# A change to a kernel

A Trainium2 kernel in raw Bass for eight cores. Each change is traced through the code before it is run; then its result is given, and at the end why.

## The inputs

From the reference program:

~~~python
kernel_name = 'mk_seq_postln_d1_jaxref_1024_cd908d'
def setup_inputs(seed: int = 0):
    np.random.seed(seed)
    _w = jnp.asarray
    def _L0_attn_setup():
        import jax, jax.numpy as jnp
        import numpy as np
        DIM = 1024
        NUM_HEADS = 16
        HEAD_DIM = DIM // NUM_HEADS
        WINDOW = 256
        SCALE = HEAD_DIM ** (-0.5)
        key = jax.random.key(seed)
        ks = jax.random.split(key, 5)
        B, L = (4, 4096)
        x = jax.random.normal(ks[0], (B, L, DIM), dtype=jnp.float32)
        q_w = jax.random.normal(ks[1], (DIM, DIM), dtype=jnp.float32) * DIM ** (-0.5)
        kv_w = jax.random.normal(ks[2], (2 * HEAD_DIM, DIM), dtype=jnp.float32) * DIM ** (-0.5)
        proj_w = jax.random.normal(ks[3], (DIM, DIM), dtype=jnp.float32) * DIM ** (-0.5)
        proj_b = jax.random.normal(ks[4], (DIM,), dtype=jnp.float32) * 0.01
        return {'x': x, 'q_w': q_w, 'kv_w': kv_w, 'proj_w': proj_w, 'proj_b': proj_b}
    _L0_attn_in = _L0_attn_setup()
    def _L0_ffn_setup():
        import jax, jax.numpy as jnp
        import numpy as np
        DIM = 1024
        HIDDEN = 3072
        SCALE = 1.0 / 127.0
        def _dequant(w_int, dtype):
            return w_int.astype(dtype) * jnp.asarray(SCALE, dtype)
        key = jax.random.key(seed)
        k_x, k_g, k_u, k_d = jax.random.split(key, 4)
        x = jax.random.normal(k_x, (4, 2048, DIM), dtype=jnp.float32)
        w_gate = jax.random.randint(k_g, (HIDDEN, DIM), -127, 128, dtype=jnp.int32)
        w_up = jax.random.randint(k_u, (HIDDEN, DIM), -127, 128, dtype=jnp.int32)
        w_down = jax.random.randint(k_d, (DIM, HIDDEN), -127, 128, dtype=jnp.int32)
        return {'x': x, 'w_gate': w_gate, 'w_up': w_up, 'w_down': w_down}
    _L0_ffn_in = _L0_ffn_setup()
    _d = {
        "L0_attn_x": _L0_attn_in["x"],
        "L0_attn_q_w": _L0_attn_in["q_w"],
        "L0_attn_kv_w": _L0_attn_in["kv_w"],
        "L0_attn_proj_w": _L0_attn_in["proj_w"],
        "L0_attn_proj_b": _L0_attn_in["proj_b"],
        "L0_ffn_w_gate": _L0_ffn_in["w_gate"],
        "L0_ffn_w_up": _L0_ffn_in["w_up"],
        "L0_ffn_w_down": _L0_ffn_in["w_down"],
    }
    _x0 = _d["L0_attn_x"]
    _d["L0_attn_x"] = jax.random.normal(jax.random.fold_in(jax.random.key(seed), 1), (1, 16384, 1024), dtype=_x0.dtype)
    del _x0
    return _d
~~~

## The kernel

This version passes the check below. Parts that the changes do not touch are left out, as marked.

~~~python
import numpy as np
from contextlib import ExitStack
import concourse.bass as bass
import concourse.mybir as mybir
from concourse.bass_utils import run_bass_kernel_spmd
F32 = mybir.dt.float32
BF16 = mybir.dt.bfloat16
I8 = mybir.dt.int8
AF = mybir.ActivationFunctionType
ALU = mybir.AluOpType
AX = mybir.AxisListType
NCORES = 8
DM = 1024
DC = 8
HID = 3072
HC = 24
NH = 16
HD = 64
WIN = 256
T = 2048
CT = 512
NCK = T // CT
NTC = CT // 128
NPAIR = 8
NWGU = 4
NRB = 4
NX2 = 6
NTB = 3
NE = 3
NSUB = 6
KSUB = HC // NSUB
NU = 16
QSCALE = 0.125
FS = 1.0 / 127.0
EPS = 1e-5
RN = 1.0 / DM
HW = [(h, wt) for h in range(2) for wt in range(2)]
def unit(u):
    c, i = divmod(u, NU)
    return i % NPAIR, 2 * c + i // NPAIR
def proj_rb(c, t):
    return t if c == 0 else t % 2
def down_rb(c, t):
    return 2 + t % 2
def x2_slot(c, t):
    return (4 * c + t) % NX2
def make_order():
    order = []
    late = []
    clock = [0]
    qn = [0]
    pairs = [0]
    def put(*step):
        order.append(step)
    def later(n, f):
        late.append((clock[0] + n, f))
    def tick(n=1):
        clock[0] += n
        now = [f for (at, f) in late if at <= clock[0]]
        late[:] = [(at, f) for (at, f) in late if at > clock[0]]
        for f in now:
            f()
    def flush():
        while late:
            tick()
    def q_bank():
        qn[0] += 1
        return 5 + qn[0] % 2
    def next_pair():
        pairs[0] += 1
        return 2 * (pairs[0] % 2)
    def kv(c):
        put("KV", c, q_bank())
        later(1, lambda: put("VT", c))
    def q(c, j):
        put("Q", c, j, q_bank())
    class Attn:
        def __init__(self, c, banks):
            self.u0, self.banks, self.k, self.due = NU * c, banks, 0, None
        def done(self):
            return self.k >= NU + 3
        def slot(self):
            k, u = self.k, self.u0 + self.k
            self.k += 1
            sb = self.banks[k % len(self.banks)]
            if 0 <= k - 2 < NU:
                put("AT", u - 2)
            if k < NU:
                put("S", u, sb)
            if 0 <= k - 3 < NU:
                put("AV", u - 3)
            if k < NU:
                put("softmax", u, sb)
            if 0 <= k - 1 < NU:
                self.due = u - 1
        def settle(self):
            if self.due is not None:
                put("norm", self.due)
                self.due = None
    def proj(c, t, d_out=3, d_tr=5):
        put("proj", c, t, next_pair())
        later(d_out, lambda: put("out1", c, t))
        later(d_tr, lambda: put("x2T", c, t))
    def gu(c, m):
        pb = next_pair()
        put("G", c, m, pb)
        yield
        put("U", c, m, pb)
        nxt = c * HC + m + NWGU - 1
        if c * HC + m > 0 and nxt < NCK * HC:
            put("wgu", nxt)
        yield
    def down(c, t):
        pb = next_pair()
        def fin():
            put("out2", c, t)
            put("store", c, t)
        for s in range(NSUB):
            put("down", c, t, pb, s)
            if s == NSUB - 1:
                later(2, fin)
            yield s
    for gm in range(NWGU):
        put("wgu", gm)
    put("wd", 0)
    put("wd", 1)
    for t in range(NTC):
        put("x0", 0, t)
    pro = []
    for c in range(NCK):
        pro.append(lambda c=c: kv(c))
        for j in range(NPAIR):
            pro.append(lambda c=c, j=j: q(c, j))
    att = Attn(0, (0, 2))
    n_hold = 5
    head, hold = pro[:-n_hold], pro[-n_hold:]
    started = 0
    nxt = 2.0
    for i, f in enumerate(head):
        f()
        tick()
        if i == 16:
            for t in range(NTC):
                put("bias", 0, t)
        while not att.done() and i >= nxt:
            att.slot()
            att.settle()
            nxt += 1.6
        if att.k >= 12 and started < 2 and i >= 20:
            proj(0, started)
            tick()
            started += 1
    while not att.done():
        att.slot()
        att.settle()
    while started < NTC:
        proj(0, started)
        tick()
        started += 1
    for f in hold:
        f()
        tick()
    flush()
    put("wd", 2)
    def chunk(c):
        for m in range(HC):
            yield from gu(c, m)
            if m in (8, 10):
                put("x0", c + 1, (m - 8) // 2)
            if m in (12, 14):
                put("bias", c + 1, (m - 12) // 2)
            if m in (17, 20):
                yield from project(c + 1, 0 if m == 17 else 1)
        for t in range(NTC):
            yield from down(c, t)
            if t < 2:
                yield from project(c + 1, t + 2)
    def project(c, t):
        put("proj", c, t, next_pair())
        yield
        later(3, lambda: put("out1", c, t))
        later(4, lambda: between.append(("x2T", c, t)))
        if t < 2:
            later(4, lambda: put("x0", c, t + 2))
            later(9, lambda: put("bias", c, t + 2))
        yield
    between = []
    for c in range(NCK - 1):
        att = Attn(c + 1, (5,))
        for beat, _ in enumerate(chunk(c)):
            if beat % 3 == 0 and not att.done():
                att.slot()
            elif between and beat % 3 == 1:
                put(*between.pop(0))
            tick()
            if beat % 3 == 1:
                att.settle()
        assert att.done()
        flush()
        while between:
            put(*between.pop(0))
    c = NCK - 1
    for m in range(HC):
        for _ in gu(c, m):
            tick()
    for t in range(NTC - 1):
        for _ in down(c, t):
            tick()
    pb = next_pair()
    for n in range(2):
        for s in range(NSUB):
            put("downh", c, NTC - 1, pb, n, s)
            tick()
# ... lines 214 to 217 left out
def psum_of(step):
    kind = step[0]
    if kind in ("KV", "Q"):
        return (step[-1],)
    if kind in ("S", "proj"):
        return (step[-1], step[-1] + 1)
    if kind in ("G", "U"):
# ... lines 225 to 229 left out
    if kind in ("VT", "AT", "x2T"):
        return (7,)
    return (4,) if kind == "AV" else ()
def bank_turns(order):
    turn, used = {}, [0] * 8
    for step in order:
        for b in psum_of(step):
            turn[use_of(step), b] = used[b]
            used[b] += 1
    return turn
def use_of(step):
    kind = step[0]
    if kind in ("KV", "VT", "S", "AT", "AV"):
        return (kind, step[1])
    if kind in ("Q", "proj", "x2T"):
        return (kind, step[1], step[2])
    if kind in ("G", "U"):
        return ("GU", step[1], step[2])
    return ("down", step[1], step[2])
def build_program():
    nc = bass.Bass("TRN2", target_bir_lowering=False)
    xtm_d = nc.dram_tensor("xtm", [T, DM], F32, kind="ExternalInput").ap()
    xfc_d = nc.dram_tensor("xfc", [NCK, 128, DC, CT], F32, kind="ExternalInput").ap()
    wq_d = nc.dram_tensor("wq", [NPAIR, 128, DC * 128], F32, kind="ExternalInput").ap()
    wkv_d = nc.dram_tensor("wkv", [128, DC * 128], F32, kind="ExternalInput").ap()
    wp_d = nc.dram_tensor("wp", [128, DC, DM], F32, kind="ExternalInput").ap()
    brep_d = nc.dram_tensor("brep", [128, DM], F32, kind="ExternalInput").ap()
    wgu_d = nc.dram_tensor("wgu", [HC, 128, 2, DC * 128], I8, kind="ExternalInput").ap()
    wd_d = nc.dram_tensor("wd", [128, HC, DM], I8, kind="ExternalInput").ap()
    y_d = nc.dram_tensor("y", [T, DM], F32, kind="ExternalOutput").ap()
    order = make_order()
# ... lines 261 to 263 left out
    qbank = {use_of(s): s[-1] for s in order if s[0] in ("KV", "Q")}
    LASTP = next(s[1] for s in order if s[0] == "lastout")
    LASTD = ("down", NCK - 1, NTC - 1)
    with ExitStack() as ctx:
        sb = lambda name, shape, dt: ctx.enter_context(nc.sbuf_tensor(name, shape, dt))
        sem = lambda name: ctx.enter_context(nc.semaphore(name))
# ... lines 270 to 275 left out
        kr_sb = sb("krep", [128, T], BF16)
# ... lines 277 to 287 left out
        rr_sb = sb("rr", [128, 4, 4], F32)
        ln_sb = sb("ln", [128, 4, 4], F32)
        lt_sb = sb("lt", [128, 12], F32)
        psall = ctx.enter_context(nc.psum_tensor("ps", [128, 8, 512], F32))
        H_v = H_sb[:, :].rearrange("p (m t) -> p m t", m=HC)
        wq_v = H_sb[:, 0:NPAIR * DC * 128].rearrange(
            "p (j k f) -> p j k f", j=NPAIR, k=DC)
        X2_v = H_sb[:, NPAIR * DC * 128:HC * CT].rearrange("p (k t) -> p k t", k=DC)
        X3_v = wd_sb[:, 20:24, :].rearrange("p a (k t) -> p (a k) t", t=CT)
        wkv_sb = x2s_sb[:, 4, :].rearrange("p (k f) -> p k f", k=DC)
        vtmp_sb = x2s_sb[:, 5, 0:CT]
        x2d_sb = QO_sb[:, 0, 0:DM]
        def xbuf(b):
            return X_sb[:, b, :, :] if b < 2 else (X2_v if b == 2 else X3_v)
        def bank(i):
            return psall[:, i, :]
        def bank2(i):
            return psall[:, i:i + 2, :]
        def bankB(i):
            return psall[:, i, :].bitcast(BF16)
        full = [sem(f"full{b}") for b in range(8)]
        free = [sem(f"free{b}") for b in range(8)]
        s_ident, s_consts, s_pool = sem("ident"), sem("consts"), sem("pool")
        s_vtmp, s_khi = sem("vtmp"), sem("khi")
        s_max, s_recip, s_norm = sem("rowmax"), sem("recip"), sem("norm")
        s_tanh = sem("tanh")
        s_sq, s_rstd, s_out = sem("sq"), sem("rstd"), sem("out")
        s_last = sem("lastv")
        s_lastc = sem("lastc")
        d_x = [[sem("x0a"), sem("x0b")], [sem("x1")], [sem("x2")], [sem("x3")]]
        d_wkv = sem("dwkv")
        d_wq = [sem(f"dwq{j}") for j in range(NPAIR)]
        d_wp = [sem(f"dwp{h}") for h in range(2)]
        d_wd = [sem(f"dwd{h}") for h in range(3)]
        d_wgu = [sem(f"dwgu{q}") for q in range(NWGU)]
        d_x0 = [sem(f"dx0{r}") for r in range(NRB)]
        d_bias = [sem(f"dbias{r}") for r in range(NRB)]
        d_st = [sem(f"dst{r}") for r in range(NRB)]
        d_last = [sem(f"dlast{n}") for n in range(2)]
        def got(use, b):
            return turn[use, b] + 1
        def x0_loads(c, t):
            return sum(1 for s in order[:order.index(("x0", c, t)) + 1]
                       if s[0] == "x0" and proj_rb(s[1], s[2]) == proj_rb(c, t))
        def stores(c, t):
            return sum(1 for s in order[:order.index(("store", c, t))]
                       if s[0] == "store" and down_rb(s[1], s[2]) == down_rb(c, t)) \
                if (c, t) != LASTD[1:] else \
                sum(1 for s in order if s[0] == "store" and down_rb(s[1], s[2]) == down_rb(c, t))
        x0_n = {(c, t): x0_loads(c, t) for c in range(NCK) for t in range(NTC)}
        st_n = {(c, t): stores(c, t) for c in range(NCK) for t in range(NTC)}
        ln_n = {}
        for s in order:
            if s[0] == "proj" or (s[0] == "down" and s[4] == NSUB - 1):
                ln_n["LN1" if s[0] == "proj" else "LN2", s[1], s[2]] = len(ln_n)
        out_n = {}
        for s in order:
            if s[0] in ("out1", "out2"):
                out_n["LN1" if s[0] == "out1" else "LN2", s[1], s[2]] = len(out_n) + 1
        CONSTS = [0.0, 1.0, -0.5]
        for i, cv in enumerate(CONSTS):
            nc.const_aps.register(F32, float(cv), cpool[:, i:i + 1])
        neghalf = cpool[:, 2:3]
        def tensor_program(t):
            def claim(use, b):
                if turn[use, b] > 0:
                    t.wait_ge(free[b], turn[use, b])
            def group(out, pieces, done=None, tpos=None):
                last = None
                for i, (lhs, rhs) in enumerate(pieces):
                    last = t.matmul(out, lhs, rhs, start=i == 0,
                                    stop=i == len(pieces) - 1, tile_position=tpos)
                if done is not None:
                    last.then_inc(done, 1)
            t.wait_ge(s_ident, 1)
            for _ in range(56):
                t.matmul(bank(0)[:, 0:128], identB[:, :], identB[:, :],
                         start=True, stop=True)
            x_seen = set()
            def wait_x(c, part):
                if (c, part) not in x_seen:
                    x_seen.add((c, part))
                    t.wait_ge(d_x[c][part], 16)
            for step in order:
                kind = step[0]
                if kind == "KV":
                    _, c, b = step
                    if c == 0:
                        t.wait_ge(d_wkv, 16)
                    claim(("KV", c), b)
                    for k in range(DC):
                        if k % 4 == 0:
                            wait_x(c, k // 4 if c == 0 else 0)
                        mm = t.matmul(bank(b)[:, 0:CT], wkv_sb[:, k, :], xbuf(c)[:, k, :],
                                      start=k == 0, stop=k == DC - 1)
                    mm.then_inc(full[b], 1)
                elif kind == "VT":
                    c = step[1]
                    claim(("VT", c), 7)
                    if c == 0:
                        t.wait_ge(s_ident, 2)
                    t.wait_ge(s_vtmp, c + 1)
                    for i in range(4):
                        mm = t.transpose(bankB(7)[:, i * 64:(i + 1) * 64],
                                         vtmp_sb[64:128, i * 128:(i + 1) * 128],
                                         identB2[64:128, 0:64])
                    mm.then_inc(full[7], 1)
                elif kind == "Q":
                    _, c, j, b = step
                    if c == 0:
                        t.wait_ge(d_wq[j], 16)
                    claim(("Q", c, j), b)
                    group(bank(b)[:, 0:CT],
                          [(wq_v[:, j, k, :], xbuf(c)[:, k, :]) for k in range(DC)],
                          full[b])
                elif kind == "S":
                    _, u, b = step
                    j, w = unit(u)
                    c = w // 2
                    qb, kb = qbank["Q", c, j], qbank["KV", c]
                    claim(("S", u), b)
                    claim(("S", u), b + 1)
                    if u < NU:
                        t.wait_ge(free[qb], got(("Q", c, j), qb))
                    if u % NU == 0:
                        if c > 0:
                            for jj in range(6, 8):
                                t.wait_ge(free[qbank["Q", c, jj]],
                                          got(("Q", c, jj), qbank["Q", c, jj]))
                        t.wait_ge(free[kb], got(("KV", c), kb))
                    for wt in range(2):
                        for h in range(2):
# ... lines 420 to 425 left out
                            if wt == 1:
                                mm.then_inc(full[b + h], 1)
                elif kind == "AT":
                    u = step[1]
                    claim(("AT", u), 7)
                    t.wait_ge(s_norm, u + 1)
                    for h in range(2):
                        for cc in range(2):
                            for wt in range(2):
                                off = h * 512 + cc * 256 + wt * 128
                                mm = t.transpose(
                                    bankB(7)[:, off:off + 128],
                                    e_sb[:, u % NE, 2 * h + wt, cc * 128:(cc + 1) * 128],
                                    identB[:, :])
                    mm.then_inc(full[7], 1)
                elif kind == "AV":
                    u = step[1]
                    j, w = unit(u)
                    claim(("AV", u), 4)
                    t.wait_ge(free[7], got(("AT", u), 7))
                    if u % NU in (0, NPAIR):
                        t.wait_ge(free[7], got(("VT", w // 2), 7))
                    half = u % 2
                    for cc in range(2):
                        for h in range(2):
                            mm = t.matmul(
                                bank(4)[h * 64:(h + 1) * 64, half * 256:(half + 1) * 256],
                                vt_sb[:, 2 * w + cc, :], at_sb[:, u % 2, 2 * h + cc, :],
                                start=cc == 0, stop=cc == 1, tile_position=(0, h * 64))
                    mm.then_inc(full[4], 1)
                elif kind == "proj":
                    _, c, ti, b = step
                    use = ("proj", c, ti)
                    if c == 0 and ti == 0:
                        t.wait_ge(d_wp[0], 16)
                        t.wait_ge(d_wp[1], 16)
                    claim(use, b)
                    claim(use, b + 1)
                    t.wait_ge(free[4], got(("AV", NU * c + NPAIR * (ti // 2) + NPAIR - 1), 4))
                    tok = slice(c * CT + ti * 128, c * CT + (ti + 1) * 128)
                    for k in range(DC):
                        for n in range(2):
# ... lines 468 to 470 left out
                            if k == DC - 1:
                                mm.then_inc(full[b + n], 1)
                elif kind == "x2T":
                    _, c, ti = step
                    claim(("x2T", c, ti), 7)
                    t.wait_ge(s_out, out_n["LN1", c, ti])
                    for k in range(DC):
                        mm = t.transpose(bankB(7)[:, k * 128:(k + 1) * 128],
                                         x2s_sb[:, x2_slot(c, ti), k * 128:(k + 1) * 128],
                                         identB[:, :])
                    mm.then_inc(full[7], 1)
                elif kind in ("G", "U"):
                    _, c, m, b = step
                    gm = c * HC + m
                    a = 0 if kind == "G" else 1
                    if m == 0 and a == 0:
                        t.wait_ge(free[7], got(("x2T", c, NTC - 1), 7))
                    if a == 0:
                        t.wait_ge(d_wgu[gm % NWGU], 16 * (gm // NWGU + 1))
# ... lines 490 to 494 left out
                elif kind == "down":
# ... lines 496 to 501 left out
                    if ti == 0:
                        if c == 0 and s in (0, 2, 4):
                            t.wait_ge(d_wd[s // 2], 16)
                        hb = pair["GU", c, ks[-1]] + 1
                        t.wait_ge(free[hb], got(("GU", c, ks[-1]), hb))
                        hb = pair["GU", c, ks[-2]] + 1
                        t.wait_ge(free[hb], got(("GU", c, ks[-2]), hb))
                    for k in ks:
                        for n in range(2):
# ... lines 511 to 514 left out
                            if k == HC - 1:
                                mm.then_inc(full[b + n], 1)
                elif kind == "downh":
                    _, c, ti, b, n, s = step
# ... lines 519 to 525 left out
                    if s == NSUB - 1:
                        mm.then_inc(full[b + n], 1)
        def vector_program(v):
            lt = lambda i: lt_sb[:, i:i + 1]
            def ln_head(name, c, ti, b, use, rb, other, scale):
                n = ln_n[name, c, ti]
                st = ln_sb[:, n % 4, :]
                r = rb_sb[:, rb, :]
                v.wait_ge(full[b + 1], got(use, b + 1))
                v.scalar_tensor_tensor(
                    r.rearrange("p (a w) -> p a w", a=2), bank2(b), scale,
                    other.rearrange("p (a w) -> p a w", a=2),
                    ALU.mult, ALU.add, accum_out=st[:, 0:1]).then_inc(free[b], 1)
                v.wait_ge(free[b], got(use, b))
                v.tensor_scalar_mul(st[:, 1:2], st[:, 0:1], -RN).then_inc(free[b + 1], 1)
            def ln_tail(name, c, ti, rb, dst):
                n = ln_n[name, c, ti]
                st = ln_sb[:, n % 4, :]
                v.wait_ge(s_rstd, n + 1)
                v.tensor_scalar(dst, rb_sb[:, rb, :], st[:, 1:2], st[:, 3:4],
                                ALU.add, ALU.mult).then_inc(s_out, 1)
            for step in order:
                kind = step[0]
                if kind == "KV":
                    _, c, b = step
                    cs = slice(c * CT, (c + 1) * CT)
                    v.wait_ge(full[b], got(("KV", c), b))
                    v.tensor_copy(vtmp_sb[64:128, :],
                                  bank(b)[64:128, :]).then_inc(s_vtmp, 1)
                    v.wait_ge(s_khi, c + 1)
                    v.tensor_copy(kr_sb[0:64, cs], bank(b)[0:64, :]).then_inc(free[b], 1)
                elif kind == "VT":
                    c = step[1]
                    v.wait_ge(full[7], got(("VT", c), 7))
                    v.tensor_copy(
                        vt_sb[:, 4 * c:4 * c + 4, :],
                        bankB(7)[:, 0:256].rearrange("p (c d) -> p c d", c=4)
                    ).then_inc(free[7], 1)
                elif kind == "Q" and step[2] % 2 == 1:
                    _, c, j, b = step
                    v.wait_ge(full[b], got(("Q", c, j), b))
                    v.tensor_scalar_mul(QO_sb[:, j, c * CT:(c + 1) * CT],
                                        bank(b)[:, 0:CT], QSCALE).then_inc(free[b], 1)
                elif kind == "softmax":
                    _, u, b = step
                    v.wait_ge(full[b + 1], got(("S", u), b + 1))
                    v.tensor_reduce(
                        nm_sb[:, u % 4, :],
                        bank2(b).rearrange("p a (t u) -> p (a t) u", t=2),
                        AX.X, ALU.max, negate=True).then_inc(s_max, 1)
                elif kind == "norm":
                    u = step[1]
                    b = sbank[u] + 1
                    v.wait_ge(free[b], got(("S", u), b))
                    v.reciprocal(rr_sb[:, u % 4, :],
                                 sums_sb[:, u % 4, :]).then_inc(s_recip, 1)
                    v.wait_ge(s_recip, u + 1)
                    for x in range(4):
                        mul = v.tensor_scalar_mul(e_sb[:, u % NE, x, :],
                                                  e_sb[:, u % NE, x, :],
                                                  rr_sb[:, u % 4, x:x + 1])
                    mul.then_inc(s_norm, 1)
                elif kind == "AT":
                    u = step[1]
                    v.wait_ge(full[7], got(("AT", u), 7))
                    v.tensor_copy(
                        at_sb[:, u % 2, :, :],
                        bankB(7)[:, 0:1024].rearrange("p (x w) -> p x w", x=4)
                    ).then_inc(free[7], 1)
                elif kind == "proj":
                    _, c, ti, b = step
                    v.wait_ge(d_bias[proj_rb(c, ti)], 16 * x0_n[c, ti])
                    ln_head("LN1", c, ti, b, ("proj", c, ti), proj_rb(c, ti),
                            rb_sb[:, proj_rb(c, ti), :], 1.0)
                elif kind == "out1":
                    _, c, ti = step
                    ln_tail("LN1", c, ti, proj_rb(c, ti), x2s_sb[:, x2_slot(c, ti), :])
                elif kind == "x2T":
                    _, c, ti = step
                    v.wait_ge(full[7], got(("x2T", c, ti), 7))
                    v.tensor_copy(
                        xbuf((c + 1) % 2)[:, :, ti * 128:(ti + 1) * 128],
                        bankB(7)[:, 0:1024].rearrange("p (k w) -> p k w", k=DC)
                    ).then_inc(free[7], 1)
                elif kind == "U":
                    _, c, m, b = step
# ... lines 612 to 614 left out
                    v.scalar_tensor_tensor(
                        tb_sb[:, gm % NTB, :], tb_sb[:, gm % NTB, :], 1.0,
                        bank(b)[:, 0:CT], ALU.add, ALU.mult).then_inc(free[b], 1)
                    v.wait_ge(full[b + 1], got(use, b + 1))
                    v.wait_ge(free[b], got(use, b))
                    v.scalar_tensor_tensor(
                        H_v[:, m, :], tb_sb[:, gm % NTB, :], 0.5 * FS * FS,
                        bank(b + 1)[:, 0:CT], ALU.mult, ALU.mult).then_inc(free[b + 1], 1)
                elif kind == "down" and step[4] == NSUB - 1:
                    _, c, ti, b, _ = step
# ... lines 625 to 631 left out
                elif kind == "lasth":
# ... lines 633 to 635 left out
                    if n == 0:
                        v.wait_ge(d_st[down_rb(c, ti)], 16 * st_n[c, ti])
                    v.wait_ge(full[b + n], got(LASTD, b + n))
                    v.scalar_tensor_tensor(
                        rb_sb[:, down_rb(c, ti), half], bank(b + n), FS,
# ... lines 641 to 666 left out
        def scalar_program(s):
            lt = lambda i: lt_sb[:, i:i + 1]
            s.wait_ge(s_consts, 1)
            s.activation(cpool[:, 4:5], cpool[:, 0:1], AF.Exp)
            def square(name, c, ti, rb):
                n = ln_n[name, c, ti]
                st = ln_sb[:, n % 4, :]
                use = ("proj" if name == "LN1" else "down", c, ti)
                b = pair[use] + 1
                s.wait_ge(free[b], got(use, b))
                old = 4 * c + ti - NX2
                if name == "LN1" and old >= 0:
                    s.wait_ge(s_sq, ln_n["LN2", old // 4, old % 4] + 1)
                s.activation(x2s_sb[:, x2_slot(c, ti), :], rb_sb[:, rb, :], AF.Square,
                             bias=st[:, 1:2], accum_out=st[:, 2:3]).then_inc(s_sq, 1)
            for step in order:
                kind = step[0]
                if kind == "KV":
                    _, c, b = step
                    s.wait_ge(s_vtmp, c + 1)
                    s.activation(kr_sb[64:128, c * CT:(c + 1) * CT], bank(b)[0:64, :],
                                 AF.Copy).then_inc(s_khi, 1)
                elif kind == "Q" and step[2] % 2 == 0:
                    _, c, j, b = step
                    s.wait_ge(full[b], got(("Q", c, j), b))
                    s.activation(QO_sb[:, j, c * CT:(c + 1) * CT], bank(b)[:, 0:CT],
                                 AF.Copy, scale=QSCALE).then_inc(free[b], 1)
                elif kind == "softmax":
                    _, u, b = step
                    s.wait_ge(s_max, u + 1)
                    for x, (h, wt) in enumerate(HW):
                        ex = s.activation(
                            e_sb[:, u % NE, x, :], bank(b + h)[:, wt * 256:(wt + 1) * 256],
                            AF.Exp, bias=nm_sb[:, u % 4, x:x + 1],
                            accum_out=sums_sb[:, u % 4, x:x + 1])
                        if wt == 1:
                            ex.then_inc(free[b + h], 1)
                elif kind == "AV":
                    u = step[1]
                    j, w = unit(u)
                    half = u % 2
                    s.wait_ge(full[4], got(("AV", u), 4))
                    s.activation(QO_sb[:, j, w * 256:(w + 1) * 256],
                                 bank(4)[:, half * 256:(half + 1) * 256],
                                 AF.Copy).then_inc(free[4], 1)
                elif kind == "proj":
                    _, c, ti, b = step
                    square("LN1", c, ti, proj_rb(c, ti))
                elif kind == "down" and step[4] == NSUB - 1:
                    square("LN2", step[1], step[2], down_rb(step[1], step[2]))
                elif kind == "G":
                    _, c, m, b = step
                    gm = c * HC + m
                    s.wait_ge(full[b], got(("GU", c, m), b))
                    s.activation(tb_sb[:, gm % NTB, :], bank(b)[:, 0:CT], AF.Tanh,
                                 scale=0.5 * FS).then_inc(s_tanh, 1)
                elif kind == "lasth":
                    n = step[2]
                    half = slice(n * 512, (n + 1) * 512)
                    s.wait_ge(s_last, 2 + n)
                    s.activation(x2d_sb[:, half], rb_sb[:, down_rb(*LASTD[1:]), half],
                                 AF.Square, bias=lt(2),
                                 accum_out=lt(3 + n)).then_inc(s_lastc, 1)
                    if n == 0:
                        s.activation(cpool[:, 4:5], cpool[:, 1:2], AF.Sqrt)
                elif kind == "lastout":
                    s.wait_ge(s_last, 8)
                    s.activation(lt(9), lt(8), AF.Sqrt, scale=RN,
                                 bias=lt(7)).then_inc(s_lastc, 1)
                    _, c, ti = LASTD
                    row0 = c * CT + ti * 128
# ... lines 738 to 740 left out
        def gpsimd_program(g):
            g.dma_start(X_sb[:, 0, 0:4, :], xfc_d[0, :, 0:4, :]).then_inc(d_x[0][0], 16)
            g.dma_start(wkv_sb, wkv_d.rearrange("p (k f) -> p k f", k=DC)).then_inc(d_wkv, 16)
            g.dma_start(X_sb[:, 0, 4:8, :], xfc_d[0, :, 4:8, :]).then_inc(d_x[0][1], 16)
            for i, cv in enumerate(CONSTS):
                last = g.memset(cpool[:, i:i + 1], float(cv))
# ... lines 747 to 757 left out
            for j in range(NPAIR):
                g.dma_start(wq_v[:, j, :, :],
                            wq_d[j, :, :].rearrange("p (k f) -> p k f", k=DC)
                            ).then_inc(d_wq[j], 16)
            g.dma_start(X_sb[:, 1, :, :], xfc_d[1, :, :, :]).then_inc(d_x[1][0], 16)
            g.dma_start(X2_v, xfc_d[2, :, :, :]).then_inc(d_x[2][0], 16)
            for h in range(2):
                g.dma_start(wp_sb[:, 4 * h:4 * h + 4, :],
                            wp_d[:, 4 * h:4 * h + 4, :]).then_inc(d_wp[h], 16)
            g.dma_start(X3_v, xfc_d[3, :, :, :]).then_inc(d_x[3][0], 16)
            def rstd(name, c, ti):
                n = ln_n[name, c, ti]
                st = ln_sb[:, n % 4, :]
                g.wait_ge(s_sq, n + 1)
                g.tensor_scalar(st[:, 2:3], st[:, 2:3], RN, EPS,
                                ALU.mult, ALU.add).then_inc(s_pool, 1)
                g.wait_ge(s_pool, 3 + n)
                g.tensor_tensor(st[:, 3:4], st[:, 2:3], neghalf, ALU.pow).then_inc(s_rstd, 1)
            for step in order:
                kind = step[0]
                if kind == "wgu":
                    gm = step[1]
                    if gm >= NWGU:
                        old = ("GU", (gm - NWGU) // HC, (gm - NWGU) % HC)
                        b = pair[old] + 1
                        g.wait_ge(full[b], got(old, b))
                    g.dma_start(wgu_sb[:, gm % NWGU, :, :, :],
                                wgu_d[gm % HC, :, :, :].rearrange("p a (k f) -> p a k f", k=DC)
                                ).then_inc(d_wgu[gm % NWGU], 16)
                elif kind == "wd":
                    h = step[1]
                    if h == 2:
                        b = qbank["Q", 3, 7]
                        g.wait_ge(full[b], got(("Q", 3, 7), b))
                    g.dma_start(wd_sb[:, 8 * h:8 * h + 8, :],
                                wd_d[:, 8 * h:8 * h + 8, :]).then_inc(d_wd[h], 16)
                elif kind == "bias":
                    _, c, ti = step
                    rb = proj_rb(c, ti)
                    g.wait_ge(d_x0[rb], 16 * x0_n[c, ti])
                    g.dma_start(rb_sb[:, rb, :], brep_d[:, :],
                                accum_op=ALU.add).then_inc(d_bias[rb], 16)
                elif kind == "proj":
                    rstd("LN1", step[1], step[2])
                elif kind == "down" and step[4] == NSUB - 1:
                    rstd("LN2", step[1], step[2])
        def sync_program(y):
            for step in order:
                kind = step[0]
                if kind == "x0":
                    _, c, ti = step
                    row0 = c * CT + ti * 128
                    if c == 0 and ti == 0:
                        y.wait_ge(d_wp[1], 16)
                    elif c > 0:
                        before = [s for s in order[:order.index(step)] if s[0] == "x0"
                                  and proj_rb(s[1], s[2]) == proj_rb(c, ti)][-1]
                        y.wait_ge(s_out, out_n["LN1", before[1], before[2]])
                    y.dma_start(rb_sb[:, proj_rb(c, ti), :],
                                xtm_d[row0:row0 + 128, :]).then_inc(d_x0[proj_rb(c, ti)], 16)
                elif kind == "store":
                    _, c, ti = step
                    row0 = c * CT + ti * 128
                    y.wait_ge(s_out, out_n["LN2", c, ti])
                    y.dma_start(y_d[row0:row0 + 128, :],
                                rb_sb[:, down_rb(c, ti), :]).then_inc(d_st[down_rb(c, ti)], 16)
# ... lines 824 to 828 left out
            for r in (2, 3):
                y.wait_ge(d_st[r], 16 * sum(1 for s in order if s[0] == "store"
                                            and down_rb(s[1], s[2]) == r))
            for n in range(2):
                y.wait_ge(d_last[n], 16)
# ... lines 834 to 841 left out
_NC_CACHE = []
# ... lines 843 to 845 left out
    def kmaj(wT, kc):
        return np.ascontiguousarray(
            wT.reshape(kc, 128, wT.shape[1]).transpose(1, 0, 2))
    def tile_w(wT, mc, kc):
        return np.ascontiguousarray(
            wT.reshape(kc, 128, mc, 128).transpose(2, 1, 0, 3).reshape(
                mc, 128, kc * 128))
# ... lines 853 to 877 left out
~~~

## The check

Each version is built for the chip and then run in the instruction-level simulator with its race detector on. The run must end, and the outputs must be finite and agree with the reference within bounds. A version can fail by a data race, a semaphore race, a deadlock, NaN or inf, wrong values, a read of memory that it has not written, or a refusal by the build. The simulator fills memory that was never written with NaN and refuses most reads of bytes that still belong to an earlier tile.

## Change 1, to the kernel above

~~~diff
--- before.py
+++ after.py
@@ -30,6 +30,8 @@
 NSUB = 6
 KSUB = HC // NSUB
 NU = 16
+PROJ_AFTER = (24, 28, 32, 33)
+OUT, TR = 3, 4
 QSCALE = 0.125
 FS = 1.0 / 127.0
 EPS = 1e-5
@@ -48,8 +50,8 @@
     order = []
     late = []
     clock = [0]
-    qn = [0]
-    pairs = [0]
+    taken = [-4, -3, -2, -1]
+    between = []
     def put(*step):
         order.append(step)
     def later(n, f):
@@ -63,44 +65,36 @@
     def flush():
         while late:
             tick()
-    def q_bank():
-        qn[0] += 1
-        return 5 + qn[0] % 2
+    def next_bank():
+        b = min(range(4), key=lambda i: taken[i])
+        taken[b] = len(order)
+        return b
     def next_pair():
-        pairs[0] += 1
-        return 2 * (pairs[0] % 2)
-    def kv(c):
-        put("KV", c, q_bank())
-        later(1, lambda: put("VT", c))
-    def q(c, j):
-        put("Q", c, j, q_bank())
+        b = min((0, 2), key=lambda i: max(taken[i:i + 2]))
+        taken[b] = taken[b + 1] = len(order)
+        return b
     class Attn:
-        def __init__(self, c, banks):
-            self.u0, self.banks, self.k, self.due = NU * c, banks, 0, None
+        def __init__(self, c):
+            self.u0, self.k, self.due = NU * c, 0, None
         def done(self):
             return self.k >= NU + 3
         def slot(self):
             k, u = self.k, self.u0 + self.k
             self.k += 1
-            sb = self.banks[k % len(self.banks)]
             if 0 <= k - 2 < NU:
                 put("AT", u - 2)
             if k < NU:
-                put("S", u, sb)
+                put("S", u, 5)
             if 0 <= k - 3 < NU:
                 put("AV", u - 3)
             if k < NU:
-                put("softmax", u, sb)
+                put("softmax", u, 5)
             if 0 <= k - 1 < NU:
                 self.due = u - 1
         def settle(self):
             if self.due is not None:
                 put("norm", self.due)
                 self.due = None
-    def proj(c, t, d_out=3, d_tr=5):
-        put("proj", c, t, next_pair())
-        later(d_out, lambda: put("out1", c, t))
-        later(d_tr, lambda: put("x2T", c, t))
     def gu(c, m):
         pb = next_pair()
         put("G", c, m, pb)
@@ -122,46 +116,24 @@
             yield s
     for gm in range(NWGU):
         put("wgu", gm)
+    for t in range(NTC):
+        put("x0", 0, t)
+        put("bias", 0, t)
     put("wd", 0)
     put("wd", 1)
-    for t in range(NTC):
-        put("x0", 0, t)
-    pro = []
-    for c in range(NCK):
-        pro.append(lambda c=c: kv(c))
-        for j in range(NPAIR):
-            pro.append(lambda c=c, j=j: q(c, j))
-    att = Attn(0, (0, 2))
-    n_hold = 5
-    head, hold = pro[:-n_hold], pro[-n_hold:]
-    started = 0
-    nxt = 2.0
-    for i, f in enumerate(head):
-        f()
-        tick()
-        if i == 16:
-            for t in range(NTC):
-                put("bias", 0, t)
-        while not att.done() and i >= nxt:
-            att.slot()
-            att.settle()
-            nxt += 1.6
-        if att.k >= 12 and started < 2 and i >= 20:
-            proj(0, started)
-            tick()
-            started += 1
-    while not att.done():
-        att.slot()
-        att.settle()
-    while started < NTC:
-        proj(0, started)
-        tick()
-        started += 1
-    for f in hold:
-        f()
-        tick()
-    flush()
-    put("wd", 2)
+    def inputs():
+        n = 0
+        for c in range(NCK):
+            for j in range(-1, NPAIR):
+                if j < 0:
+                    put("KV", c, next_bank())
+                    later(2, lambda c=c: between.append(("VT", c)))
+                else:
+                    put("Q", c, j, next_bank())
+                yield
+                if n in PROJ_AFTER:
+                    yield from project(0, PROJ_AFTER.index(n))
+                n += 1
     def chunk(c):
         for m in range(HC):
             yield from gu(c, m)
@@ -176,17 +148,33 @@
             if t < 2:
                 yield from project(c + 1, t + 2)
     def project(c, t):
-        put("proj", c, t, next_pair())
+        pb = next_pair()
+        put("proj", c, t, pb)
         yield
-        later(3, lambda: put("out1", c, t))
-        later(4, lambda: between.append(("x2T", c, t)))
-        if t < 2:
-            later(4, lambda: put("x0", c, t + 2))
-            later(9, lambda: put("bias", c, t + 2))
         yield
-    between = []
+        put("ln1", c, t, pb)
+        later(OUT, lambda: put("out1", c, t))
+        later(TR, lambda: between.append(("x2T", c, t)))
+        if c > 0 and t < 2:
+            later(2, lambda: put("x0", c, t + 2))
+            later(7, lambda: put("bias", c, t + 2))
+    att = Attn(0)
+    due = 2
+    for beat, _ in enumerate(inputs()):
+        tick()
+        if beat == due and not att.done():
+            att.slot()
+            att.settle()
+            due += 2 if att.k < NU else 1
+        elif between:
+            put(*between.pop(0))
+    put("wd", 2)
+    while late or between:
+        tick()
+        while between:
+            put(*between.pop(0))
     for c in range(NCK - 1):
-        att = Attn(c + 1, (5,))
+        att = Attn(c + 1)
         for beat, _ in enumerate(chunk(c)):
             if beat % 3 == 0 and not att.done():
                 att.slot()
@@ -308,7 +296,7 @@
         full = [sem(f"full{b}") for b in range(8)]
         free = [sem(f"free{b}") for b in range(8)]
         s_ident, s_consts, s_pool = sem("ident"), sem("consts"), sem("pool")
-        s_vtmp, s_khi = sem("vtmp"), sem("khi")
+        s_khi = sem("khi")
         s_max, s_recip, s_norm = sem("rowmax"), sem("recip"), sem("norm")
         s_tanh = sem("tanh")
         s_sq, s_rstd, s_out = sem("sq"), sem("rstd"), sem("out")
@@ -338,8 +326,8 @@
         st_n = {(c, t): stores(c, t) for c in range(NCK) for t in range(NTC)}
         ln_n = {}
         for s in order:
-            if s[0] == "proj" or (s[0] == "down" and s[4] == NSUB - 1):
-                ln_n["LN1" if s[0] == "proj" else "LN2", s[1], s[2]] = len(ln_n)
+            if s[0] == "ln1" or (s[0] == "down" and s[4] == NSUB - 1):
+                ln_n["LN1" if s[0] == "ln1" else "LN2", s[1], s[2]] = len(ln_n)
         out_n = {}
         for s in order:
             if s[0] in ("out1", "out2"):
@@ -386,7 +374,8 @@
                     claim(("VT", c), 7)
                     if c == 0:
                         t.wait_ge(s_ident, 2)
-                    t.wait_ge(s_vtmp, c + 1)
+                    kb = qbank["KV", c]
+                    t.wait_ge(free[kb], got(("KV", c), kb))
                     for i in range(4):
                         mm = t.transpose(bankB(7)[:, i * 64:(i + 1) * 64],
                                          vtmp_sb[64:128, i * 128:(i + 1) * 128],
@@ -550,10 +539,10 @@
                     _, c, b = step
                     cs = slice(c * CT, (c + 1) * CT)
                     v.wait_ge(full[b], got(("KV", c), b))
+                    v.tensor_copy(kr_sb[0:64, cs], bank(b)[0:64, :])
+                    v.wait_ge(s_khi, c + 1)
                     v.tensor_copy(vtmp_sb[64:128, :],
-                                  bank(b)[64:128, :]).then_inc(s_vtmp, 1)
-                    v.wait_ge(s_khi, c + 1)
-                    v.tensor_copy(kr_sb[0:64, cs], bank(b)[0:64, :]).then_inc(free[b], 1)
+                                  bank(b)[64:128, :]).then_inc(free[b], 1)
                 elif kind == "VT":
                     c = step[1]
                     v.wait_ge(full[7], got(("VT", c), 7))
@@ -592,7 +581,7 @@
                         at_sb[:, u % 2, :, :],
                         bankB(7)[:, 0:1024].rearrange("p (x w) -> p x w", x=4)
                     ).then_inc(free[7], 1)
-                elif kind == "proj":
+                elif kind == "ln1":
                     _, c, ti, b = step
                     v.wait_ge(d_bias[proj_rb(c, ti)], 16 * x0_n[c, ti])
                     ln_head("LN1", c, ti, b, ("proj", c, ti), proj_rb(c, ti),
@@ -683,7 +672,7 @@
                 kind = step[0]
                 if kind == "KV":
                     _, c, b = step
-                    s.wait_ge(s_vtmp, c + 1)
+                    s.wait_ge(full[b], got(("KV", c), b))
                     s.activation(kr_sb[64:128, c * CT:(c + 1) * CT], bank(b)[0:64, :],
                                  AF.Copy).then_inc(s_khi, 1)
                 elif kind == "Q" and step[2] % 2 == 0:
@@ -709,7 +698,7 @@
                     s.activation(QO_sb[:, j, w * 256:(w + 1) * 256],
                                  bank(4)[:, half * 256:(half + 1) * 256],
                                  AF.Copy).then_inc(free[4], 1)
-                elif kind == "proj":
+                elif kind == "ln1":
                     _, c, ti, b = step
                     square("LN1", c, ti, proj_rb(c, ti))
                 elif kind == "down" and step[4] == NSUB - 1:
@@ -797,7 +786,7 @@
                     g.wait_ge(d_x0[rb], 16 * x0_n[c, ti])
                     g.dma_start(rb_sb[:, rb, :], brep_d[:, :],
                                 accum_op=ALU.add).then_inc(d_bias[rb], 16)
-                elif kind == "proj":
+                elif kind == "ln1":
                     rstd("LN1", step[1], step[2])
                 elif kind == "down" and step[4] == NSUB - 1:
                     rstd("LN2", step[1], step[2])
@@ -808,7 +797,7 @@
                     _, c, ti = step
                     row0 = c * CT + ti * 128
                     if c == 0 and ti == 0:
-                        y.wait_ge(d_wp[1], 16)
+                        y.wait_ge(d_x[2][0], 16)
                     elif c > 0:
                         before = [s for s in order[:order.index(step)] if s[0] == "x0"
                                   and proj_rb(s[1], s[2]) == proj_rb(c, ti)][-1]
~~~

### Trace

**1. The diff, hunk by hunk.**
- Constants: `PROJ_AFTER = (24, 28, 32, 33)`, `OUT, TR = 3, 4`.
- Bank choice: `q_bank` (banks 5, 6) becomes `next_bank` over banks 0-3. `next_pair` picks the older of pairs 0 and 2.
- `Attn`: scores always use banks 5 and 6. The old `kv`, `q` and `proj` helpers go.
- Prologue: `inputs()` yields KV, Q and project steps; VT and x2T go through `between`; x0 and bias come before wd.
- `project`: a new step `ln1` follows `proj`. The x0 and bias delays become 2 and 7, only for `c > 0`.
- `s_vtmp` is removed. VT on TensorE waits on `free[kb]`.
- KV on VectorE: its two copies swap. KV on ScalarE waits on `full[b]`.
- LN1 work on VectorE, ScalarE and GpSimd, and `ln_n`, move to `ln1`.
- The first x0 load waits on `d_x[2][0]`.

**2. Banks of the prologue.** `taken` starts at -4..-1, so KV(0) takes bank 0, Q(0,0) bank 1, Q(0,1) bank 2, Q(0,2) bank 3, Q(0,3) bank 0. Could a bank's next user come before the previous reader in an engine's program? Each Q or KV is one step, so its evacuation sits at that step. For proj, the evacuation is `ln1`, two yields later. Inside `yield from project(...)` no other Q or KV is produced, and `put("ln1", c, t, pb)` runs before control returns to `inputs()`. The same holds in `chunk`: G of the next m follows `ln1`. The warm-up matmuls into bank 0 and KV(0) are both TensorE, which the Trainium skill says runs matmuls in program order. No cycle arises from the banks.

**3. Attention against the inputs.** Beat 0 is KV(0), beat 1 Q(0,0), beat 2 Q(0,1) plus slot 0. Slots fall at 2, 4, ... 32, then 33, 34, 35. Unit 0 needs Q(0,0), put at beat 1; unit 1, at beat 4, needs Q(0,1); unit 7, at beat 16, needs Q(0,7), put at beat 8. AV(7) is at slot 10, beat 22. n = 24 is beat 24, so proj(0,0) is at beat 25, after AV(7). Then n = 28 is beat 30, proj(0,1) is at 31, n = 32 is beat 36, and proj(0,2) is at 37. AV(15) is at slot 18, beat 35, so the wait on `free[4]` is met by an earlier step. proj(0,3) comes at beat 40. No deadlock here.

**4. VT and vtmp.** KV(0) is at clock 0; its VT fires in the tick of beat 1, not a slot beat, and is put there. KV(1) at beat 9 fires at beat 10, a slot beat, and is put at 11. KV(3), at beat 29, fires at 30 and is put at 31. Each VT precedes the next KV, and VectorE's VT waits on `full[7]` before the next overwrite of `vtmp_sb`. First reader: `t.wait_ge(free[kb], got(("KV", c), kb))`, and `free[b]` now comes from the copy that writes `vtmp_sb`. That read is covered.

**5. LN1 bookkeeping.** Do `ln_n` and the waits `s_sq`, `s_rstd` and `s_pool` (3 + n) agree? `ln_n` is counted at `ln1`, and VectorE, ScalarE and GpSimd all act at `ln1`, so order and counts coincide. `psum_of` of `ln1` falls to the printed last line and gives `()`, unless a left-out line names it; none of its bank turns is needed. `out1` comes 3 ticks after `ln1`, and `x2T` enters `between` after 4, so x2T follows `out1`.

**6. Early x0 and bias.** GpSimd now blocks on `d_x0[0]` at the first bias. Sync issues that load after `d_x[2][0]`, whose DMA GpSimd issues unconditionally before its loop. That closes. For `c > 0`, x0 of (c, 2) is put before out1 of (c, 0), but sync waits on `s_out` for it; out1 needs rstd, already placed earlier on GpSimd. The bias then waits for x0 without holding the rstd it depends on. No cycle.

**7. Buffer overlays.** x2T of chunk 0 writes `xbuf(1)`, last read by Q(1,7) at n = 17, before any proj. Slots 4 and 5 of `x2s_sb` hold wkv and vtmp; chunk 0 uses 0-3 only, and chunk 1 follows the inputs. wd 2 waits on `full` of Q(3,7) before overwriting X3. These close.

**8. KV evacuation.** Before, VectorE read `bank(b)[64:128]` and incremented `s_vtmp`; ScalarE waited on it, read `bank(b)[0:64]` and incremented `s_khi`; VectorE waited on that before reading `bank(b)[0:64]`. The three reads of the bank were a chain.

Now VectorE runs `v.wait_ge(full[b], got(("KV", c), b))`, then `v.tensor_copy(kr_sb[0:64, cs], bank(b)[0:64, :])`. ScalarE runs `s.wait_ge(full[b], got(("KV", c), b))`, then `s.activation(kr_sb[64:128, ...], bank(b)[0:64, :], AF.Copy)`. Is there any order between these two? `s_khi` is waited on by VectorE only after its first copy, so it orders only the second. ScalarE waits on nothing VectorE produces for this turn. Both are released by the same increment of `full[b]`.

For c = 0, b = 0: `full[0]` reaches 1, both engines are otherwise idle at the first step, and both read partitions 0-63 of bank 0, 512 fp32 columns each. The Trainium skill's PSUM page says two engines on one bank and quadrant at once raise a collision, VectorE read with ScalarE read included, and that colliding reads mostly return wrong data. Quadrants 0 and 1 are shared. The SBUF destinations are disjoint, so only the PSUM side is at issue.

**9. Do other places share it?** Q is read by one engine, by parity of j. Softmax: ScalarE waits on `s_max`, after VectorE's reduce. In `norm`, VectorE touches SBUF only. The LN1 square reads `rb_sb`, after `free[b + 1]`. AV in bank 4 is read by ScalarE only. The KV pair stands alone, and it recurs for c = 1, 2, 3.

**10. VectorE's first copy has no increment.** S waits on `free[kb]`, incremented by the later copy on the same FIFO queue; that later copy also covers ScalarE's half through `s_khi`. This one is plausible as it stands.

**11. Weighing.** Scheduling, counts and overlays hold on the printed lines. The fault met first would be in KV(0): VectorE and ScalarE reading the same bank and quadrants with nothing ordering them, on every schedule. The uncertainty is whether the simulator counts two reads as a conflict. The forecast is a PSUM bank conflict reported at the KV evacuation.

Verdict before the run: it fails with a data race (chance of passing: 35 in 100).

### Result

The version failed with a data race.

~~~text
PsumBankConflict: PSUM bank conflict (core 0): DVE READ(ps) and the earlier Activation READ(ps) both use PSUM bank 0, partitions 0-31, and nothing orders them: the earlier instruction is Activation instruction #2 and engine DVE is only synchronized with Activation instructions through #0.
Prior Instruction I-6561 : ACT Activation out=[dt.bfloat16@krep_set+131072:[[2048, 64], [1, 512]]] in=[dt.float32@ps_set:[[4096, 64], [1, 512]], 0, 1, 0] func=ActivationFunctionType.Copy  update:S[khi]++1
Current Instruction I-5048 : DVE TensorCopy out=[dt.bfloat16@krep_set:[[2048, 64], [1, 512]]] in=[dt.float32@ps_set:[[4096, 64], [1, 512]]] 
~~~

## Trying a fix

Step 8 found this fault. The message's DVE TensorCopy and Activation Copy are its two reads of PSUM bank 0, meeting on partitions 0-31. A repair must order DVE's read of partitions 0-63 after `s_khi`; restoring the copy order does so without `s_vtmp`, leaving only disjoint quadrants unordered.

~~~diff
--- before.py
+++ after.py
@@ -540,8 +540,8 @@
                     cs = slice(c * CT, (c + 1) * CT)
                     v.wait_ge(full[b], got(("KV", c), b))
-                    v.tensor_copy(kr_sb[0:64, cs], bank(b)[0:64, :])
+                    v.tensor_copy(vtmp_sb[64:128, :],
+                                  bank(b)[64:128, :])
                     v.wait_ge(s_khi, c + 1)
-                    v.tensor_copy(vtmp_sb[64:128, :],
-                                  bank(b)[64:128, :]).then_inc(free[b], 1)
+                    v.tensor_copy(kr_sb[0:64, cs], bank(b)[0:64, :]).then_inc(free[b], 1)
                 elif kind == "VT":
                     c = step[1]
~~~

The first VectorE copy now reads partitions 64-127 while ScalarE reads 0-63, and VectorE enters 0-63 only after `s_khi`. The final copy still raises `free[b]`, following the `vtmp_sb` copy on one queue, as the last multiply does for `s_norm`, so VT stays covered. No count changes. The risks are a detector that tests whole banks, though its message names partitions 0-31, and a second fault in the new schedule or left-out lines. A pass is likely. Chance of passing: 85 in 100.

The patched version passed the check.

The pass shows that the check lets the two engines read disjoint quadrants of one bank unordered; the patched version was not run on a chip. The message names partitions 0-31, but its two reads each cover 64 partitions from 0, so they met on 32-63 as well. The patch cures the fault and keeps the dropped `s_vtmp`, giving up only the change's copy order. "A repair must order DVE's read of partitions 0-63 after `s_khi`" is too strong: ScalarE's read could instead wait for VectorE's. The printed lines show no other place to mend.

## Why change 1 failed

The rule, in the message and on the Trainium skill's PSUM page, is that two engines may not access one bank and quadrant together, reads included. In the passing kernel `s_vtmp` held ScalarE back until VectorE's read of partitions 64-127 was done, and `s_khi` held back VectorE's read of 0-63. That page measured error 1004 and mostly wrong data, so a chip is likely harmed when the reads overlap (not run).

The trace in hindsight. The forecast before change 1's run was right, and for the right cause; step 8 decided it.

Step 4 has one false place: KV(3)'s VT "is put at 31". Both x2T(0,0) and VT(3) come due in the tick of beat 30, with x2T first in `late`. Beat 31 therefore puts x2T(0,0), beats 32 to 35 are slots, and VT(3) is put at beat 36. No later KV exists, so the conclusion holds.

Step 9's "stands alone" rested partly on left-out lines for `U`, `down` and `lasth`. Step 11's doubt is settled: the checker counts two reads. The patched version passed, so no second fault was hidden behind this one in the check.

To carry over. When a change lets two engines access one PSUM bank with nothing ordering them, as when both start on the same semaphore count, check bank and 32-partition quadrant for each pair of accesses left unordered, since reads against reads collide and disjoint destinations do not help.
